# A change to a kernel

A Trainium2 kernel in raw Bass. Each change is traced through the code before it is run; then its result is given, and at the end why.

## The inputs

The reference program's inputs, by name, type and shape:

~~~text
x: float32 [6250, 256]
src: int32 [100000]
dst: int32 [100000]
edge_attr_64: float32 [100000, 64]
edge_type_6: int32 [100000]
edge_weight: float32 [100000]
node_type_3: int32 [6250]
L0_gnn_ln_g: float32 [256]
L0_gnn_ln_b: float32 [256]
L0_gnn_Wq: float32 [256, 256]
L0_gnn_bq: float32 [256]
L0_gnn_Wk: float32 [256, 256]
L0_gnn_bk: float32 [256]
L0_gnn_Wv: float32 [256, 256]
L0_gnn_bv: float32 [256]
L0_gnn_Wo: float32 [256, 256]
L0_gnn_bo: float32 [256]
L0_gnn_Wdk: float32 [256, 64]
L0_gnn_bdk: float32 [256]
L0_gnn_Wdv: float32 [256, 64]
L0_gnn_bdv: float32 [256]
L1_gnn_Wk: float32 [3, 256, 256]
L1_gnn_bk: float32 [3, 256]
L1_gnn_Wq: float32 [3, 256, 256]
L1_gnn_bq: float32 [3, 256]
L1_gnn_Wv: float32 [3, 256, 256]
L1_gnn_bv: float32 [3, 256]
L1_gnn_Wa: float32 [3, 256, 256]
L1_gnn_ba: float32 [3, 256]
L1_gnn_rel_pri: float32 [6, 4]
L1_gnn_rel_att: float32 [6, 4, 64, 64]
L1_gnn_rel_msg: float32 [6, 4, 64, 64]
L1_gnn_skip: float32 [3]
L1_gnn_ln_g: float32 [3, 256]
L1_gnn_ln_b: float32 [3, 256]
~~~

## The kernel

This version passes the check below. Parts that the changes do not touch are left out, as marked.

~~~python
from contextlib import ExitStack
import numpy as np
import concourse.bass as bass
from concourse import mybir
F32 = mybir.dt.float32
F32R = mybir.dt.float32r
BF16 = mybir.dt.bfloat16
I32 = mybir.dt.int32
ALU = mybir.AluOpType
ACT = mybir.ActivationFunctionType
AX = mybir.AxisListType.X
ds = bass.ds
P = 128
N, E, D, R = 6250, 100000, 256, 64
TYPES, RELS, HEADS = 3, 6, 4
DK = D // HEADS
# ... lines 17 to 31 left out
T0, T1 = 4, 3
CH0, CH1 = T0 * P, T1 * P
U = 8
# ... lines 35 to 37 left out
PARTS = 3
Q_ROW = PARTS * D + 2
# ... lines 40 to 46 left out
    def slot(self, depth):
        return self.off % depth
# ... lines 49 to 59 left out
def wait(eng, sem, item, lag=0, per=1, extra=0):
    value = item.count(lag, per, extra)
    if not (isinstance(value, int) and value <= 0):
        eng.wait_ge(sem, value)
# ... lines 64 to 70 left out
def run_stages(eng, n, stages, unroll):
    most = max(lag for lag, _ in stages)
# ... lines 73 to 87 left out
def run_chunks(eng, steps, stages):
    most = max(lag for lag, _ in stages)
    for s in range(2 * U):
        for lag, f in stages:
            if s >= lag:
                f(Item(s // U, s % U - lag, U))
    with eng.Fori(2, steps) as i:
        for u in range(U):
            for lag, f in stages:
                f(Item(i, u - lag, U))
    for e in range(most):
        for lag, f in stages:
            if e < lag:
                f(Item(steps, e - lag, U))
def halves(ap):
    return ap.rearrange("(c p) n -> p c n", p=P)
def build(nc, x, rec, edge_feat_t, node_type, w0, out):
    with ExitStack() as top:
# ... lines 106 to 123 left out
        acc_d = dram("acc1_table", [(SUBS + 1) * SEG, HEADS * (DK + 1)])
# ... lines 125 to 132 left out
        before = nc.snapshot_sems()
# ... lines 134 to 138 left out
        c.update(w1=w1, w1_loaded=w1_loaded)
# ... lines 140 to 145 left out
def prepare(nc, c):
# ... lines 147 to 149 left out
    with ExitStack() as ctx:
        def sb(name, shape, dt=F32):
            return ctx.enter_context(nc.sbuf_tensor(name, shape, dt))
# ... lines 153 to 201 left out
        filled = sem("prep_filled")
# ... lines 203 to 213 left out
        with nc.Block() as block:
            @block.sync
            def _(sp):
# ... lines 217 to 237 left out
            def _(pool):
# ... lines 239 to 246 left out
            def _(act):
                act.wait_ge(clipped, 1)
                act.wait_ge(filled, 1)
# ... lines 250 to 252 left out
            def _(pe):
# ... lines 254 to 278 left out
            def _(dve):
# ... lines 280 to 284 left out
                dve.memset(half_pi[:], float(np.pi) / 2).then_inc(filled, 1)
# ... lines 286 to 397 left out
                m0, m1 = CH0 // MINI, CH1 // MINI
# ... lines 399 to 411 left out
def nodes_0(nc, c):
# ... lines 413 to 415 left out
    with ExitStack() as ctx:
        def sb(name, shape, dt=F32):
            return ctx.enter_context(nc.sbuf_tensor(name, shape, dt))
        def ps(name, shape):
            return ctx.enter_context(nc.psum_tensor(name, shape, F32))
# ... lines 421 to 438 left out
        xnT_p = [ps(f"xnT_p{k}", [P, HALF, GROUP]) for k in range(2)]
        q_p = [ps(f"q_p{k}", [GROUP, D]) for k in range(2)]
        kv_p = [ps(f"kv_p{k}", [GROUP, 2 * D]) for k in range(2)]
# ... lines 442 to 455 left out
        with nc.Block() as block:
            @block.sync
            def _(sp):
# ... lines 459 to 486 left out
            def _(pool):
# ... lines 488 to 503 left out
            def _(act):
# ... lines 505 to 533 left out
                def first_part(it):
# ... lines 535 to 538 left out
                    act.copy(q_parts[k][0:GROUP, 0:D], q[k][:]).then_inc(q_first, 1)
                def second_part(it):
                    k = it.slot(4)
                    wait(act, q_left, it)
                    act.copy(q_parts[k][0:GROUP, D:2 * D], q_rest[k][:]).then_inc(q_second, 1)
# ... lines 544 to 546 left out
            def _(dve):
                def node_of(k):
                    return q_parts[k][:, PARTS * D:Q_ROW].bitcast(F32)
# ... lines 550 to 607 left out
            def _(pe):
# ... lines 609 to 629 left out
def edges_0(nc, c):
    sem, sems = c["sem"], c["sems"]
    w0 = c["w0"]
    with ExitStack() as ctx:
        def sb(name, shape, dt=F32):
            return ctx.enter_context(nc.sbuf_tensor(name, shape, dt))
        def ps(name, shape):
            return ctx.enter_context(nc.psum_tensor(name, shape, F32))
        LAST = 96
# ... lines 639 to 646 left out
        ones = sb("edge_ones", [LAST + 1 - R, CH0])
# ... lines 648 to 660 left out
        gates_p = [ps(f"gates_p{t}", [P, 2 * D]) for t in range(T0)]
        qe_p = ps("qe_p", [P, T0, D])
        hotT_p = ps("hotT_p", [GROUP, T0, P])
        sum_p = ps("sum_p", [GROUP, 2, D])
        w_loaded, filled = sem("w_edge_loaded"), sem("edge0_filled")
# ... lines 666 to 675 left out
        LOADS = 3
        def first_of(s):
            return q_blk[s][:, PARTS * D:Q_ROW].bitcast(F32)
        with nc.Block() as block:
            @block.sync
            def _(sp):
                sp.wait_ge(filled, 1)
# ... lines 683 to 685 left out
                steps = chunk_steps(sp, c["steps0"])
# ... lines 687 to 728 left out
                run_chunks(sp, steps, ((0, load), (5, store)))
                sp.wait_ge(stored, Item(steps, -1, U).count(per=16))
# ... lines 731 to 733 left out
            def _(pool):
                steps = chunk_steps(pool, c["steps0"])
                def gather(it):
                    k = it.slot(U)
                    wait_slot(pool, loaded, it, LOADS)
# ... lines 739 to 754 left out
                run_chunks(pool, steps, ((1, split_rest), (0, gather)))
            @block.scalar
            def _(act):
                steps = chunk_steps(act, c["steps0"])
                def split_lead(it):
                    k, s = it.slot(2), it.slot(U)
                    wait_slot(act, loaded, it, LOADS)
                    wait(act, gates_summed, it, 2, per=T0)
                    act.copy(parts[k][0:R, :], feat[s][:]).then_inc(lead_ready, 1)
                    act.copy(lead[k][0:R, :], feat[s][:]).then_inc(lead_ready, 1)
                def hot_out(it):
# ... lines 766 to 768 left out
                    act.copy(hotT[k][:], hotT_p[:]).then_inc(hotT_ready, 1)
# ... lines 770 to 780 left out
                run_chunks(act, steps, ((1, hot_out), (0, split_lead), (2, attn_silu), (1, gates_silu)))
            @block.vector
            def _(dve):
                dve.memset(w_raw[R:LAST + 1, :], 0.0).then_inc(filled, 1)
                dve.memset(ones[:], 1.0).then_inc(filled, 1)
                for k in range(U):
                    dve.memset(total[k][:], 0.0).then_inc(filled, 1)
                dve.wait_ge(filled, U + 2)
                for k in range(2):
                    dve.tensor_copy(lead[k][R:LAST + 1, :], ones[:])
# ... lines 791 to 799 left out
                steps = chunk_steps(dve, c["steps0"])
                def locate(it):
                    k, s = it.slot(2), it.slot(U)
                    wait_slot(dve, loaded, it, LOADS)
# ... lines 804 to 816 left out
                def q_times_k(it):
# ... lines 818 to 820 left out
                    dve.tensor_tensor(qk[k][:], qe_p[:], kv[s][:, :, 0:D], ALU.mult).then_inc(qk_ready, 1)
# ... lines 822 to 850 left out
                run_chunks(dve, steps, ((2, q_times_k), (0, locate), (2, scores), (0, one_hot), (2, weights),
                                        (3, add_total), (2, messages)))
            @block.tensor
            def _(pe):
                pe.wait_ge(w_ready, 1)
                steps = chunk_steps(pe, c["steps0"])
# ... lines 857 to 871 left out
                def q_of_edges(it):
# ... lines 873 to 875 left out
                    for t in range(T0):
                        for j in range(PARTS):
                            ins = pe.matmul(qe_p[:, t, :], hotT[k][:, t, :], q_blk[s][0:GROUP, j * D:(j + 1) * D],
                                            start=j == 0, stop=j == PARTS - 1)
# ... lines 880 to 888 left out
                run_chunks(pe, steps, ((3, sum_messages), (1, q_of_edges), (1, edge_gates), (0, turn)))
def nodes_1(nc, c):
# ... lines 891 to 894 left out
    with ExitStack() as ctx:
        def sb(name, shape, dt=F32):
            return ctx.enter_context(nc.sbuf_tensor(name, shape, dt))
        def ps(name, shape):
            return ctx.enter_context(nc.psum_tensor(name, shape, F32))
# ... lines 900 to 921 left out
        agg_p = ps("agg_out_p", [P, 2, D])
        hT_p = ps("hT_p", [P, HALF, P])
        kv_p = ps("kv1_p", [P, 2 * D])
        q_p = ps("q1_p", [P, 2, D])
        PAIRS = RELS // 2
        rel_p = [ps(f"rel_p{k}", [P, 2, D]) for k in range(PAIRS)]
# ... lines 928 to 943 left out
        def rounds(eng, sem_list, it, depth, per=16):
# ... lines 945 to 949 left out
        with nc.Block() as block:
            @block.sync
            def _(sp):
# ... lines 953 to 983 left out
            def _(pool):
# ... lines 985 to 1013 left out
            def _(act):
                act.copy(w_lead[:], w_raw[:]).then_inc(w_lead_ready, 1)
                act.wait_ge(scaled, RELS * HALF)
                act.copy(a_lead[:], a_raw[:]).then_inc(w_lead_ready, 1)
                def agg_out(it):
# ... lines 1019 to 1021 left out
                    act.copy(aggT[k][:], aggT_p).then_inc(aggT_ready, 1)
# ... lines 1023 to 1033 left out
                def h_lead(it):
# ... lines 1035 to 1037 left out
                    act.copy(hT_lead[k][:], hT_p[:]).then_inc(hT_lead_ready, 1)
                def q_lead(it):
# ... lines 1040 to 1042 left out
                    act.copy(qT_lead[k][:], qT_p).then_inc(qT_lead_ready, 1)
                def rel_out(it):
# ... lines 1045 to 1047 left out
                    for pair in range(1, PAIRS):
                        ins = act.copy(qrel[k][:, 2 * pair * D:2 * (pair + 1) * D],
# ... lines 1050 to 1053 left out
            def _(dve):
# ... lines 1055 to 1109 left out
                    wait(dve, qT_lead_ready, it)
                    wait(dve, rel_summed, it, 2)
                    dve.tensor_tensor(qT_rest[k][:], qT_p, qT_lead[k][:], ALU.subtract).then_inc(qT_split, 1)
                def rel_out(it):
                    k = it.slot(2)
                    wait(dve, rel_summed, it)
                    rounds(dve, rel_stored, it, 2)
                    dve.tensor_copy(qrel[k][:, 0:2 * D], rel_p[0][:].rearrange("n r d -> n (r d)")).then_inc(rel_dve, 1)
                run_stages(dve, BATCHES, ((6, q_rest), (2, residual), (3, scale), (4, h_rest), (5, kvq_out),
                                          (7, rel_out)), UN)
            @block.tensor
            def _(pe):
                kind = pe.alloc_register("weight_kind")
                def turn_agg(it):
                    k = it.slot(UN)
                    wait_slot(pe, gathered, it)
                    wait(pe, x1_ready, it, 1)
                    for j in range(HALF):
                        ins = pe.transpose(aggT_p[:, j, :], agg_xh[k][:, j * P:(j + 1) * P], c["ident"][:])
                    ins.then_inc(aggT_turned, 1)
                def out_project(it):
                    k = it.slot(2)
                    wait(pe, aggT_ready, it)
                    for j in range(HALF):
                        ins = pe.matmul(agg_p[:, 1, :], aggT[k][:, j, :], w_o[:, j, :],
                                        start=j == 0, stop=j == HALF - 1)
                    ins.then_inc(out_summed, 1)
                def turn_h(it):
                    k = it.slot(UN)
                    wait(pe, h1_ready, it)
                    wait(pe, hT_split, it, 1)
                    for j in range(HALF):
                        ins = pe.transpose(hT_p[:, j, :], h1[k][:, j * P:(j + 1) * P], c["ident"][:])
                    ins.then_inc(hT_turned, 1)
                def project(it):
                    k = it.slot(2)
                    pe.reg_load(kind, c["type_of"][0:1, ds(it.index, 1)])
                    t = pe.snap(kind, min_val=0, max_val=TYPES - 1)
                    wait(pe, hT_split, it)
                    if isinstance(it.i, int) and it.index == 0:
                        pe.wait_ge(w_ready, 2)
                    def sum_parts(dst, cols):
                        for a in range(HALF):
                            lead, rest = hT_lead[k][:, a, :], hT_rest[k][:, a, :]
                            row = ds(t * HALF + a, 1)
                            pe.matmul(dst, lead, w_lead[:, row, cols], start=a == 0, stop=False)
                            pe.matmul(dst, lead, w_rest[:, row, cols], start=False, stop=False)
                            ins = pe.matmul(dst, rest, w_lead[:, row, cols], start=False, stop=a == HALF - 1)
                        return ins
                    wait(pe, kv_ready, it, 1)
                    sum_parts(kv_p[:], slice(0, 2 * D)).then_inc(kv_summed, 1)
                    wait(pe, qT_split, it, 1)
                    sum_parts(q_p[:, 0, :], slice(2 * D, 3 * D)).then_inc(q_summed, 1)
                def turn_q(it):
                    wait(pe, q_ready, it)
                    for j in range(HALF):
                        ins = pe.transpose(qT_p[:, j, :], q[it.slot(2)][:, j * P:(j + 1) * P], c["ident"][:])
                    ins.then_inc(qT_turned, 1)
                def relate(it):
                    k = it.slot(2)
                    wait(pe, qT_split, it)
                    wait(pe, rel_act, it, 1)
                    wait(pe, rel_dve, it, 1)
                    for pair in range(PAIRS):
                        rels = slice(2 * pair, 2 * pair + 2)
                        for a in range(HALF):
                            dst = rel_p[pair][:, :, a * P:(a + 1) * P]
                            pe.matmul(dst, qT_lead[k][:, a, :], a_lead[:, a, rels, :], start=True, stop=False)
                            pe.matmul(dst, qT_lead[k][:, a, :], a_rest[:, a, rels, :], start=False, stop=False)
                            ins = pe.matmul(dst, qT_rest[k][:, a, :], a_lead[:, a, rels, :], start=False, stop=True)
                    ins.then_inc(rel_summed, 1)
                run_stages(pe, BATCHES, ((6, turn_q), (2, out_project), (4, turn_h), (5, project), (1, turn_agg),
                                         (7, relate)), UN)
def edges_1(nc, c):
    sem, sems = c["sem"], c["sems"]
    w0 = c["w0"]
    with ExitStack() as ctx:
        def sb(name, shape, dt=F32):
            return ctx.enter_context(nc.sbuf_tensor(name, shape, dt))
        def ps(name, shape, dt=F32):
# ... lines 1190 to 1195 stand in the diff
        par = [sb(f"par1{k}", [P, 3]) for k in range(U)]
        kv = [sb(f"kv1c{k}", [P, T1, 2 * D]) for k in range(U)]
        dist = [sb(f"dist{k}", [SEG, CH1]) for k in range(2)]
        mask = [sb(f"mask{k}", [SEG, CH1]) for k in range(4)]
        local = [sb(f"local1{k}", [P, T1]) for k in range(2)]
        hot = [sb(f"hot1{k}", [P, T1, SEG]) for k in range(U)]
        hotT = [sb(f"hotT1{k}", [SEG, CH1]) for k in range(4)]
        qk = [sb(f"qk1{k}", [P, T1, HEADS, DK]) for k in range(2)]
        score = [sb(f"score{k}", [P, T1, HEADS]) for k in range(4)]
        rest = [[sb(f"score_rest{k}{j}", [P, T1, HEADS]) for j in range(PARTS - 1)] for k in range(2)]
        parts = [sb(f"score_parts{k}", [P, T1, PARTS, HEADS], BF16) for k in range(2)]
        partsT = [sb(f"score_partsT{k}", [PARTS * HEADS, CH1], BF16) for k in range(2)]
        junk = [sb(f"masked_scores{k}", [SEG, HEADS, CH1]) for k in range(2)]
        top = [sb(f"top{k}", [SEG, HEADS]) for k in range(U)]
        old = [sb(f"old{k}", [SEG, HEADS]) for k in range(U)]
        peak = [sb(f"peak{k}", [SEG, HEADS]) for k in range(U)]
        drop = [sb(f"drop{k}", [SEG, HEADS]) for k in range(U)]
        fade = [sb(f"fade{k}", [SEG, HEADS]) for k in range(U)]
        diff = [sb(f"diff{k}", [P, T1, HEADS]) for k in range(2)]
        capped = [sb(f"capped{k}", [P, T1, HEADS]) for k in range(2)]
        wv = [sb(f"wv{k}", [P, T1, HEADS, DK + 1]) for k in range(2)]
        faded = [sb(f"faded{k}", [SEG, HEADS, DK + 1]) for k in range(2)]
        acc = [sb(f"acc{k}", [SEG, HEADS, DK + 1]) for k in range(U)]
        qe_p = ps("qe1_p", [P, 4, D])
        score_p = ps("score_p", [SEG, HEADS, CH1])
        partsT_p = ps("partsT_p", [PARTS * HEADS, CH1], BF16)
        peak_p = ps("peak_p", [P, T1, HEADS])
        sum_p = ps("sum1_p", [SEG, HEADS, DK + 1])
        const_loaded, filled = sem("edge1_consts"), sem("edge1_filled")
        loaded, gathered = sems("edge1_loaded", U), sems("kv1_gathered", U)
        dist_ready, mask_ready, local_ready, hot_ready, hotT_ready = sem("dist1"), sem("mask1"), sem("local1"), sem("hot1"), sem("hotT1")
        qe_ready, qk_ready, score_ready = sem("qe1"), sem("qk1"), sem("score1")
        split_ready = sem("score_split")
        partsT_turned, partsT_ready, spread_ready = sem("partsT_turned"), sem("partsT_ready"), sem("score_spread")
        top_ready, old_ready, peak_ready, drop_ready = sem("top_ready"), sem("old_ready"), sem("peak_ready"), sem("drop_ready")
        of_edge_ready, diff_ready, capped_ready = sem("peak_of_edge"), sem("diff_ready"), sem("capped_ready")
# ... lines 1232 to 1238 stand in the diff
                sp.dma_start(spread_head[:], w0["spread_head"]).then_inc(const_loaded, 16)
                steps = chunk_steps(sp, c["steps1"])
                blk, k_in, first, n, at, row, later, done = (sp.alloc_register(name + "1") for name in (
                    "blk", "k_in", "first", "n", "at", "row", "later", "done"))
                used = [sp.alloc_register(f"used1{k}") for k in range(U)]
                sp.reg_mov(blk, 0)
                sp.reg_mov(k_in, 0)
                def load(it):
                    k = it.slot(U)
                    b = sp.snap(blk, min_val=0, max_val=SUBS)
                    sp.reg_load((first, n), c["runs1"][0:1, ds(b, 1), :])
                    sp.reg_mul(at, k_in, CH1 // MINI)
                    sp.reg_add(at, at, first)
                    sp.reg_mul(at, at, MINI)
                    edge = sp.snap(at, min_val=0, max_val=EP - CH1)
                    sp.reg_alu(row, blk, SUBS - 1, ALU.min)
                    sub = sp.snap(row, min_val=0, max_val=SUBS - 1)
                    sp.reg_alu(later, k_in, 1, ALU.min)
                    flag = sp.snap(later, min_val=0, max_val=1)
                    wait(sp, acc_ready, it, U)
                    sp.sem_inc(held, 1)
                    sp.dma_start(rec[k][:], c["rec_d"][ds(edge, CH1), :].rearrange("(p t) f -> p t f", t=T1)
                                 ).then_inc(loaded[k], 16)
                    sp.dma_start(qrel[k][:], c["qrel_d"][ds(sub * SEG, SEG), :]).then_inc(loaded[k], 16)
                    sp.dma_start(key[k][:], c["key_d"][:, ds(edge, CH1)].to_broadcast([SEG, CH1])
                                 ).then_inc(loaded[k], 16)
                    sp.dma_start(par[k][:], w0["par1"][ds(flag * P, P), ds(sub * 3, 3)]).then_inc(loaded[k], 16)
                    sp.reg_mov(used[k], blk)
                    sp.reg_add(k_in, k_in, 1)
                    sp.reg_alu(done, k_in, n, ALU.is_ge)
                    sp.reg_add(blk, blk, done)
                    sp.reg_alu(blk, blk, SUBS, ALU.min)
                    sp.reg_alu(done, 1, done, ALU.subtract)
                    sp.reg_mul(k_in, k_in, done)
                def store(it):
                    k = it.slot(U)
                    b = sp.snap(used[k], min_val=0, max_val=SUBS)
                    wait(sp, acc_ready, it)
                    sp.sem_inc(held, 1)
                    wait(sp, stored, it, 1, per=16)
                    sp.sem_inc(held, 1)
                    sp.dma_start(c["acc_d"][ds(b * SEG, SEG), :], acc[k][:].rearrange("s h e -> s (h e)")
                                 ).then_inc(stored, 16)
                run_chunks(sp, steps, ((0, load), (6, store)))
                sp.wait_ge(stored, Item(steps, -1, U).count(per=16))
# ... lines 1284 to 1290 stand in the diff
                    wait(pool, summed, it, U)
                    pool.sem_inc(held, 1)
                    for t in range(T1):
                        ins = pool.tensor_scalar(hot[it.slot(U)][:, t, :], c["iota"][:],
                                                 local[it.slot(2)][:, t:t + 1], None, ALU.is_equal)
                    ins.then_inc(hot_ready, 1)
                def gather(it):
                    k = it.slot(U)
                    wait_slot(pool, loaded, it, LOADS)
                    pool.sem_inc(held, 1)
                    wait(pool, wv_ready, it, U)
                    pool.sem_inc(held, 1)
                    for t in range(T1):
                        pool.indirect_dma_start(
                            kv[k][:, t, :], None, c["kv1_d"],
                            bass.IndirectOffsetOnAxis(ap=rec[k][:, t, 0:1].bitcast(I32), axis=0)
                        ).then_inc(gathered[k], 16)
                def fade_acc(it):
                    s, last = it.slot(U), it.prev().slot(U)
                    hold(pool, held, fade_ready, it.count())
                    wait(pool, acc_ready, it, 1)
                    pool.sem_inc(held, 1)
                    pool.tensor_tensor(faded[it.slot(2)][:], acc[last][:], fade[s][:].rearrange(
                        "s (h o) -> s h o", o=1).to_broadcast([SEG, HEADS, DK + 1]), ALU.mult).then_inc(faded_ready, 1)
                run_chunks(pool, steps, ((5, fade_acc), (1, one_hot), (0, gather)))
            @block.scalar
            def _(act):
                steps = chunk_steps(act, c["steps1"])
                def distances(it):
                    s = it.slot(U)
                    wait_slot(act, loaded, it, LOADS)
                    wait(act, hotT_ready, it, 2)
                    act.activation(dist[it.slot(2)][:].rearrange("s (t p) -> s t p", p=P),
                                   key[s][:].rearrange("s (p t) -> s t p", t=T1), ACT.Abs,
                                   bias=par[s][0:SEG, 0:1]).then_inc(dist_ready, 1)
                def transposed_hot(it):
                    wait(act, dist_ready, it)
                    wait(act, of_edge_ready, it, 4)
                    wait(act, mask_ready, it, 4)
                    act.activation(hotT[it.slot(4)][:], dist[it.slot(2)][:], ACT.Relu, bias=c["one"][0:SEG, :],
                                   scale=-1.0).then_inc(hotT_ready, 1)
                def masks(it):
                    k = it.slot(4)
                    wait(act, hotT_ready, it)
                    wait(act, top_ready, it, 4, per=HEADS)
                    act.activation(mask[k][:], hotT[k][:], ACT.Identity, bias=c["minus_big"][0:SEG, :],
                                   scale=BIG).then_inc(mask_ready, 1)
                def weights(it):
                    k, s = it.slot(2), it.slot(U)
                    wait(act, capped_ready, it)
                    wait(act, summed, it, 2)
                    act.activation(wv[k][:, :, :, DK], capped[k][:], ACT.Exp).then_inc(weight_ready, 1)
                    wait(act, drop_ready, it)
                    wait(act, faded_ready, it, U)
                    act.activation(fade[s][:], drop[s][:], ACT.Exp).then_inc(fade_ready, 1)
                    wait(act, weight_ready, it)
                    wait_slot(act, gathered, it, T1)
                    for t in range(T1):
                        for h in range(HEADS):
                            ins = act.activation(wv[k][:, t, h, 0:DK], kv[s][:, t, D + h * DK:D + (h + 1) * DK],
                                                 ACT.Copy, scale=wv[k][:, t, h, DK:DK + 1])
                    ins.then_inc(wv_ready, 1)
                def partsT_out(it):
                    wait(act, partsT_turned, it)
                    wait(act, spread_ready, it, 2)
                    act.copy(partsT[it.slot(2)][:], partsT_p[:]).then_inc(partsT_ready, 1)
                run_chunks(act, steps, ((1, transposed_hot), (2, masks), (0, distances), (4, weights), (2, partsT_out)))
            @block.vector
            def _(dve):
# ... lines 1360 to 1367 stand in the diff
                    wait_slot(dve, loaded, it, LOADS)
                    wait(dve, hot_ready, it, 2)
                    dve.tensor_scalar(local[it.slot(2)][:], rec[s][:, :, 2], par[s][:, 1:2], None,
                                      ALU.subtract).then_inc(local_ready, 1)
                def q_times_k(it):
                    k, s = it.slot(2), it.slot(U)
                    wait(dve, qe_ready, it)
                    wait_slot(dve, gathered, it, T1)
                    wait(dve, score_ready, it, 2)
                    dve.tensor_tensor(qk[k][:].rearrange("p t h e -> p t (h e)"), qe_p[:, 0:T1, :], kv[s][:, :, 0:D],
                                      ALU.mult).then_inc(qk_ready, 1)
                def scores(it):
                    wait(dve, qk_ready, it)
                    wait(dve, diff_ready, it, 4)
                    dve.tensor_reduce(score[it.slot(4)][:], qk[it.slot(2)][:], AX, ALU.add).then_inc(score_ready, 1)
                def lead_part(j):
                    def f(it):
                        k = it.slot(2)
                        if j == 0:
                            wait(dve, score_ready, it)
                            wait(dve, partsT_turned, it, 2)
                        else:
                            dve.wait_ge(split_ready, it.count(1, 4, 2 * j))
                        src = score[it.slot(4)] if j == 0 else rest[k][j - 1]
                        dve.tensor_copy(parts[k][:, :, j, :], src[:]).then_inc(split_ready, 1)
                    return f
                def rest_part(j):
                    def f(it):
                        k = it.slot(2)
                        dve.wait_ge(split_ready, it.count(1, 4, 2 * j + 1))
                        src = score[it.slot(4)] if j == 0 else rest[k][j - 1]
                        if j == 0:
                            dve.tensor_tensor(rest[k][0][:], src[:], parts[k][:, :, j, :],
                                              ALU.subtract).then_inc(split_ready, 1)
                        else:
                            dve.tensor_tensor(parts[k][:, :, j + 1, :], src[:], parts[k][:, :, j, :],
                                              ALU.subtract).then_inc(split_ready, 1)
                    return f
                def maxima(h):
                    def f(it):
                        k, s = it.slot(2), it.slot(U)
                        if h == 0:
                            wait(dve, spread_ready, it)
                            dve.sem_inc(held, 1)
                            wait(dve, mask_ready, it)
                            dve.sem_inc(held, 1)
                            wait(dve, top_ready, it, 2, per=HEADS)
                            dve.sem_inc(held, 1)
                            wait(dve, peak_ready, it, U)
                            dve.sem_inc(held, 1)
                        dve.tensor_tensor_reduce(junk[k][:, h, :], score_p[:, h, :], mask[it.slot(4)][:], 1.0, -BIG,
                                                 ALU.add, ALU.max, top[s][:, h:h + 1]).then_inc(top_ready, 1)
                    return f
                def old_peak(it):
                    s = it.slot(U)
                    wait(dve, drop_ready, it, U)
                    wait(dve, peak_ready, it, 1)
                    dve.tensor_scalar(old[s][:], peak[it.prev().slot(U)][:], par[s][0:SEG, 2:3], None,
                                      ALU.add).then_inc(old_ready, 1)
                def new_peak(it):
                    s = it.slot(U)
                    wait(dve, old_ready, it)
                    wait(dve, top_ready, it, per=HEADS)
                    wait(dve, of_edge_ready, it, U)
                    dve.scalar_tensor_tensor(peak[s][:], top[s][:], FLOOR, old[s][:], ALU.max,
                                             ALU.max).then_inc(peak_ready, 1)
                def peak_drop(it):
                    s = it.slot(U)
                    wait(dve, peak_ready, it)
                    wait(dve, fade_ready, it, U)
                    dve.tensor_tensor(drop[s][:], old[s][:], peak[s][:], ALU.subtract).then_inc(drop_ready, 1)
                def below_peak(it):
                    wait(dve, of_edge_ready, it)
                    wait(dve, capped_ready, it, 2)
                    dve.tensor_tensor(diff[it.slot(2)][:], score[it.slot(4)][:], peak_p[:],
                                      ALU.subtract).then_inc(diff_ready, 1)
                def cap(it):
                    wait(dve, diff_ready, it)
                    wait(dve, weight_ready, it, 2)
                    dve.tensor_scalar(capped[it.slot(2)][:], diff[it.slot(2)][:], 0.0, None,
                                      ALU.min).then_inc(capped_ready, 1)
                def add_acc(it):
                    wait(dve, summed, it)
                    wait(dve, faded_ready, it)
                    wait(dve, stored, it, U, per=16)
                    dve.tensor_tensor(acc[it.slot(U)][:], faded[it.slot(2)][:], sum_p[:], ALU.add).then_inc(acc_ready, 1)
                run_chunks(dve, steps, ((2, q_times_k), (4, below_peak), (2, scores), (4, cap), (0, locate),
                                        (3, maxima(0)), (2, lead_part(0)), (3, maxima(1)), (2, rest_part(0)),
                                        (3, maxima(2)), (2, lead_part(1)), (3, maxima(3)), (2, rest_part(1)),
                                        (3, old_peak), (5, add_acc), (3, new_peak), (3, peak_drop)))
# ... lines 1458 to 1464 stand in the diff
                    wait(pe, hotT_ready, it)
                    wait(pe, qk_ready, it, 1)
# ... lines 1467 to 1472 stand in the diff
                    wait(pe, partsT_ready, it, 1)
                    for t in range(T1):
                        ins = pe.transpose(partsT_p[:, t * P:(t + 1) * P],
                                           parts[k][:, t].rearrange("p j h -> p (j h)"), identity[:])
                    ins.then_inc(partsT_turned, 1)
                def spread(it):
                    k = it.slot(2)
                    wait(pe, partsT_ready, it)
                    wait(pe, top_ready, it, 1, per=HEADS)
                    for h in range(HEADS):
                        for t in range(T1):
                            cols = slice(t * P, (t + 1) * P)
                            ins = pe.matmul(score_p[:, h, cols], spread_head[:, h, :], partsT[k][:, cols],
                                            start=True, stop=True)
                    ins.then_inc(spread_ready, 1)
                def peaks_of_edges(it):
                    k = it.slot(4)
                    wait(pe, peak_ready, it)
                    wait(pe, diff_ready, it, 1)
                    for t in range(T1):
                        ins = pe.matmul(peak_p[:, t, :], hotT[k][:, t * P:(t + 1) * P], peak[it.slot(U)][:],
                                        start=True, stop=True)
                    ins.then_inc(of_edge_ready, 1)
                def sum_values(it):
                    k, s = it.slot(2), it.slot(U)
                    wait(pe, wv_ready, it)
                    wait(pe, hot_ready, it)
                    wait(pe, acc_ready, it, 1)
                    for t in range(T1):
# ... lines 1502 to 1508 stand in the diff
    w0 = c["w0"]
    UN = 4
    KINDS = TYPES * HALF
    ROW = HEADS * (DK + 1)
    with ExitStack() as ctx:
        def sb(name, shape, dt=F32):
            return ctx.enter_context(nc.sbuf_tensor(name, shape, dt))
        def ps(name, shape):
            return ctx.enter_context(nc.psum_tensor(name, shape, F32))
        m_rel = sb("m_rel", [P, RELS, HALF, P])
        w_raw, w_a = sb("w_a_raw", [P, KINDS, D]), sb("w_a", [P, KINDS, D])
        typed = sb("typed", [P, TYPES, 3 * D])
        skip, gain, keep_h = sb("skip", [P, TYPES]), sb("gain", [P, TYPES]), sb("keep_h", [P, TYPES])
        who_in = [sb(f"who_in_o{k}", [P, 2], I32) for k in range(UN)]
        who_out = [sb(f"who_out_o{k}", [P, 2], I32) for k in range(UN)]
        acc = [sb(f"acc_in{k}", [P, RELS * ROW]) for k in range(UN)]
        x1h1 = [sb(f"x1h1_o{k}", [P, 2 * D]) for k in range(UN)]
        x1, h1 = [t[:, 0:D] for t in x1h1], [t[:, D:2 * D] for t in x1h1]
        stay = [sb(f"stay{k}", [P, 1]) for k in range(UN)]
        base = [sb(f"base{k}", [P, D]) for k in range(UN)]
        other = [sb(f"other{k}", [P, D]) for k in range(UN)]
        under = [sb(f"under{k}", [P, D]) for k in range(UN)]
        mass = [sb(f"mass_o{k}", [P, RELS * HEADS]) for k in range(2)]
        inv = [sb(f"inv{k}", [P, RELS * HEADS]) for k in range(2)]
        here = [sb(f"here{k}", [P, RELS]) for k in range(2)]
        count = [sb(f"count{k}", [P, 1]) for k in range(UN)]
        most = [sb(f"count_or_one{k}", [P, 1]) for k in range(UN)]
        per_rel = [sb(f"per_rel{k}", [P, 1]) for k in range(UN)]
        present = [sb(f"present{k}", [P, 1]) for k in range(UN)]
        absent = [sb(f"absent{k}", [P, 1]) for k in range(UN)]
        mean = [sb(f"mean{k}", [P, RELS, D]) for k in range(2)]
        meanT = [sb(f"meanT{k}", [P, RELS, HALF, P]) for k in range(2)]
        tT = [sb(f"tT{k}", [P, HALF, P]) for k in range(2)]
        mixed = [sb(f"mixed{k}", [P, D]) for k in range(UN)]
        stat = [sb(f"stat_o{k}", [P, 6]) for k in range(UN)]
        mv = [sb(f"mv_o{k}", [P, 2]) for k in range(UN)]
        std = [sb(f"std_o{k}", [P, 1]) for k in range(UN)]
        rstd = [sb(f"rstd_o{k}", [P, 1]) for k in range(UN)]
        rstd_here = [sb(f"rstd_here{k}", [P, 1]) for k in range(UN)]
        shift = [sb(f"shift_o{k}", [P, 1]) for k in range(UN)]
        normed = [sb(f"normed{k}", [P, D]) for k in range(UN)]
        res = [sb(f"res{k}", [P, D]) for k in range(UN)]
        PAIRS = RELS // 2
        meanT_p = [ps(f"meanT_p{k}", [P, 2, HALF, P]) for k in range(PAIRS)]
        tT_p = ps("tT_p", [P, HALF, P])
        trans_p = ps("trans_p", [P, D])
        w_loaded, gain_ready, w_ready = sem("w_out_loaded"), sem("gain_ready"), sem("w_out_ready")
        who_in_loaded, who_out_loaded = sems("who_in_o_loaded", UN), sems("who_out_o_loaded", UN)
        x_loaded, gathered = sems("x1h1_loaded", UN), sems("acc_gathered", UN)
        mass_ready, inv_ready, here_ready, count_ready = sem("mass_o"), sem("inv_o"), sem("here_o"), sem("count_o")
        most_ready, per_rel_ready, present_ready = sem("most_o"), sem("per_rel"), sem("present_o")
        mean_ready, meanT_turned, meanT_ready = sem("mean_o"), sem("meanT_turned"), sem("meanT_ready")
        tT_summed, tT_ready, trans_summed = sem("tT_summed"), sem("tT_ready"), sem("trans_summed")
        stay_ready, base_ready, other_ready, under_ready = sem("stay_o"), sem("base_o"), sem("other_o"), sem("under_o")
        mixed_ready, stat_ready, var_ready, std_ready = sem("mixed_o"), sem("stat_o"), sem("var_o"), sem("std_o")
        rstd_ready, here_scaled, shift_ready, normed_ready = sem("rstd_o"), sem("rstd_here"), sem("shift_o"), sem("normed_o")
        scaled_ready, res_ready = sem("scaled_o"), sem("res_o")
        stored, held = sems("out_stored", UN), sem("out_held")
        WEIGHTS = 4
        acc_rows = c["acc_d"].rearrange("(n r) f -> n (r f)", r=RELS)[0:NP, :]
        def rounds(eng, sem_list, it):
            if not (isinstance(it.i, int) and it.index < UN):
                eng.wait_ge(sem_list[it.slot(UN)], it.round(0) * 16)
        def of_heads(k):
            return acc[k][:].rearrange("n (m e) -> n m e", e=DK + 1)
        def type_of(eng, reg, it):
            eng.reg_load(reg, c["type_of"][0:1, ds(it.index, 1)])
            return eng.snap(reg, min_val=0, max_val=TYPES - 1)
        with nc.Block() as block:
            @block.sync
            def _(sp):
                for dst, src in ((m_rel[:], w0["m_rel"]), (w_raw[:], w0["w_a"].rearrange("(a p) n -> p a n", p=P)),
                                 (typed[:].rearrange("p t n -> p (t n)"),
                                  w0["typed"].rearrange("t (o n) -> o (t n)", o=1).to_broadcast([P, TYPES * 3 * D])),
                                 (skip[:], w0["skip"].to_broadcast([P, TYPES]))):
                    sp.dma_start(dst, src).then_inc(w_loaded, 16)
                def load_in(it):
                    k = it.slot(UN)
                    rows = ds(it.index * P, P)
                    rounds(sp, gathered, it)
# ... lines 1589 to 1606 left out
            def _(pool):
# ... lines 1608 to 1644 left out
            def _(act):
                act.wait_ge(w_loaded, 16 * WEIGHTS)
                act.activation(gain[:], skip[:], ACT.Sigmoid).then_inc(gain_ready, 1)
                def mean_out(it):
                    k = it.slot(2)
                    wait(act, tT_summed, it, 2)
                    for pair in range(PAIRS):
                        act.wait_ge(meanT_turned, it.count(1, PAIRS, pair + 1))
                        act.copy(meanT[k][:, 2 * pair:2 * pair + 2], meanT_p[pair][:]).then_inc(meanT_ready, 1)
                def sum_out(it):
# ... lines 1655 to 1657 left out
                    act.copy(tT[k][:], tT_p[:]).then_inc(tT_ready, 1)
# ... lines 1659 to 1671 left out
            def _(dve):
# ... lines 1673 to 1683 left out
                def masses(it):
# ... lines 1685 to 1690 left out
                    dve.tensor_scalar(here[k][:], of_heads(s)[:, ::HEADS, DK], 0.5, None, ALU.is_gt).then_inc(here_ready, 1)
# ... lines 1692 to 1699 left out
                def means(it):
# ... lines 1701 to 1704 left out
                    dve.tensor_tensor(mean[k][:].rearrange("n r (h e) -> n (r h) e", e=DK), of_heads(s)[:, :, 0:DK],
                                      inv[k][:].rearrange("n (m o) -> n m o", o=1).to_broadcast(
                                          [P, RELS * HEADS, DK]), ALU.mult).then_inc(mean_ready, 1)
# ... lines 1708 to 1793 left out
            def _(pe):
# ... lines 1795 to 1827 left out
def device_arrays(a):
# ... lines 1829 to 1835 left out
    rec[:, 0] = padded(f("src").astype(np.int32, copy=False), EP)
    rec[:, 1] = padded(f("dst").astype(np.int32, copy=False), EP, RELS * N)
    rec[:, 2] = padded(f("edge_type_6").astype(np.int32, copy=False), EP)
# ... lines 1839 to 1841 left out
    for h in range(HEADS):
# ... lines 1843 to 1851 left out
    spread_head = np.zeros((PARTS, HEADS, HEADS, SEG), np.float32)
    for h in range(HEADS):
        spread_head[:, h, h, :] = 1.0
    return {
# ... lines 1856 to 1858 left out
        "node_type": padded(f("node_type_3").astype(np.int32, copy=False), NP)[None, :],
# ... lines 1860 to 1869 left out
        "ahead": np.ascontiguousarray(np.stack([np.tri(GROUP, k=-1).T, np.ones((GROUP, GROUP))], 1).astype(np.float32)),
# ... lines 1871 to 1882 left out
        "spread_head": spread_head.reshape(PARTS * HEADS, HEADS, SEG).astype(mybir.dt.np(BF16)),
# ... lines 1884 to 1900 left out
~~~

## The check

Each version is built for the chip and then run in the instruction-level simulator with its race detector on. The run must end, and the outputs must be finite and agree with the reference within bounds. A version can fail by a data race, a semaphore race, a deadlock, NaN or inf, wrong values, a read of memory that it has not written, or a refusal by the build. The simulator fills memory that was never written with NaN and refuses most reads of bytes that still belong to an earlier tile.

## Change 1, to the kernel above

~~~diff
--- before.py
+++ after.py
@@ -1190,6 +1190,8 @@
             return ctx.enter_context(nc.psum_tensor(name, shape, dt))
         spread_head = sb("spread_head", [HEADS * PARTS, HEADS, SEG], BF16)
         identity = sb("ident_bf16", [P, P], BF16)
+        WARM = 6
+        ones = sb("warm_ones", [P, D], BF16)
         rec = [sb(f"rec1{k}", [P, T1, 4]) for k in range(U)]
         key = [sb(f"key{k}", [SEG, CH1]) for k in range(U)]
         qrel = [sb(f"qrel1{k}", [SEG, D]) for k in range(U)]
@@ -1232,7 +1234,7 @@
         weight_ready, fade_ready, wv_ready = sem("weight1"), sem("fade_ready"), sem("wv_ready")
         summed, faded_ready, acc_ready = sem("wv_summed"), sem("faded_ready"), sem("acc_ready")
         stored, held = sem("acc_stored"), sem("edge1_held")
-        LOADS = 4
+        LOADS, FILLS = 4, U + 2
         with nc.Block() as block:
             @block.sync
             def _(sp):
@@ -1284,7 +1286,7 @@
                 sp.sem_inc(held, 1)
             @block.gpsimd
             def _(pool):
-                pool.wait_ge(filled, U + 1)
+                pool.wait_ge(filled, FILLS)
                 steps = chunk_steps(pool, c["steps1"])
                 def one_hot(it):
                     hold(pool, held, local_ready, it.count())
@@ -1360,8 +1362,9 @@
                 for k in range(U):
                     dve.memset(peak[k][:], 0.0)
                     dve.memset(acc[k][:], 0.0).then_inc(filled, 1)
+                dve.memset(ones[:], 1.0).then_inc(filled, 1)
                 dve.tensor_copy(identity[:], c["ident"][:]).then_inc(filled, 1)
-                dve.wait_ge(filled, U + 1)
+                dve.wait_ge(filled, FILLS)
                 steps = chunk_steps(dve, c["steps1"])
                 def locate(it):
                     s = it.slot(U)
@@ -1458,7 +1461,7 @@
             @block.tensor
             def _(pe):
                 pe.wait_ge(const_loaded, 16)
-                pe.wait_ge(filled, U + 1)
+                pe.wait_ge(filled, FILLS)
                 steps = chunk_steps(pe, c["steps1"])
                 def q_of_edges(it):
                     k, s = it.slot(4), it.slot(U)
@@ -1467,6 +1470,9 @@
                     for t in range(T1):
                         ins = pe.matmul(qe_p[:, t, :], hotT[k][:, t * P:(t + 1) * P], qrel[s][:], start=True, stop=True)
                     ins.then_inc(qe_ready, 1)
+                def keep_warm(it):
+                    for _ in range(WARM):
+                        pe.matmul(qe_p[:, T1, :], identity[:], ones[:], start=True, stop=True)
                 def turn_parts(it):
                     k = it.slot(2)
                     wait(pe, split_ready, it, per=4)
@@ -1502,7 +1508,7 @@
                         ins = pe.matmul(sum_p[:], hot[s][:, t, :], wv[k][:, t].rearrange("p h e -> p (h e)"),
                                         start=t == 0, stop=t == T1 - 1)
                     ins.then_inc(summed, 1)
-                run_chunks(pe, steps, ((5, sum_values), (1, q_of_edges), (2, turn_parts), (3, peaks_of_edges),
+                run_chunks(pe, steps, ((5, sum_values), (1, q_of_edges), (0, keep_warm), (2, turn_parts), (3, peaks_of_edges),
                                        (2, spread)))
 def nodes_out(nc, c):
     sem, sems = c["sem"], c["sems"]
~~~

### Trace

1. The diff, hunk by hunk.
 - Adds `WARM = 6` and the SBUF tensor `ones`, named `warm_ones`, [128, 256] BF16.
 - `LOADS = 4` becomes `LOADS, FILLS = 4, U + 2`.
 - The GpSimd wait on `filled` goes from `U + 1` to `FILLS`.
 - DVE gains `dve.memset(ones[:], 1.0).then_inc(filled, 1)`, and its wait becomes `FILLS`.
 - The PE wait on `filled` becomes `FILLS`.
 - Adds `keep_warm`: six matmuls into `qe_p[:, T1, :]`, with no wait and no increment.
 - The PE stage list gains `(0, keep_warm)` right after `(1, q_of_edges)`.

2. SBUF growth. `ones` takes 256 * 2 = 512 bytes per partition. The total cannot be formed from the printed lines, and the growth is small. The name `warm_ones` differs from `edge_ones`, so the names do not collide.

3. The count on `filled`. Could `FILLS = 10` be unreachable? With `U = 8`, the loop over `acc` gives 8, `memset(ones)` gives 1 and `tensor_copy(identity)` gives 1, so the total is 10. The old value of 9 was 8 plus 1, which agrees. Pool, DVE and PE all wait for the full 10. No increment comes later than those ten, so each wait is met only when all of them are complete. DVE waits only after it has issued all ten, so no cycle forms here.

4. First reads of `ones` and `identity`. `keep_warm(0)` runs at s = 0 as the first matmul on PE, since every other stage has a lag of at least 1. Is `ones` written by then? `pe.wait_ge(filled, FILLS)` requires all ten increments, including the memset's and the identity copy's. All 128 partitions and all 256 columns of `ones` are covered by `ones[:]`. This closes.

5. Legality of the matmul. The stationary `identity[:]` is [128, 128] BF16, the moving `ones[:]` is [128, 256] BF16, and the output `qe_p[:, 3, :]` is [128, 256] fp32, or 1024 bytes. The tensor `qe_p` is `[P, 4, D]`, so index `T1 = 3` is inside it. Per partition `qe_p` is 4 * 256 * 4 = 4096 bytes, which is two banks: t = 0 and 1 in the first, t = 2 and 3 in the second. The output sits at bytes 3072 to 4095, inside one bank, provided the tensor starts on a bank boundary. The four-slot shape and `q_of_edges`'s 1 KiB outputs are consistent with that start. In any case slots 2 and 3 are neighbours.

6. Accumulation bits. Each warm matmul has `start=True`, which the Trainium skill (PSUM page) says clears the written-bits of the whole 2 KiB bank on the quadrants written. Could that spoil an open group in slot t = 2? `q_of_edges` uses `start=True, stop=True` for each t, so no partial sum is open there, and only bits are cleared, not data. The values in slot 2 survive, and slot 3 is read by nobody. No wrong sum follows.

7. PE against PE. `q_of_edges` and `keep_warm` write the same bank in program order. The TensorE page states that matmuls start and complete in program order, and both use full-array tiles, so no row-tile collision arises.

8. PE against DVE on the second bank. The reader is `dve.tensor_tensor(..., qe_p[:, 0:T1, :], kv[s][:, :, 0:D], ALU.mult)`, which covers t = 0, 1 and 2, and t = 2 lies in the bank of slot 3. Its only wait toward PE for this tensor is `wait(dve, qe_ready, it)`. Is `keep_warm` ordered before or after this read?
 - s = 0: `keep_warm(0)` only. No reader exists yet, because the first `qe_ready` comes later on the same queue.
 - s = 1: `q_of_edges(0)` waits on `hotT_ready`, then its last matmul raises `qe_ready` to 1. `keep_warm(1)` follows at once with six 256-column matmuls.
 - DVE: `q_times_k(0)` is the first stage of its s = 2 and waits for `qe_ready` of 1, the three gathers, and nothing later from PE.
 The increment belongs to an instruction before `keep_warm(1)`, so it says nothing of the six matmuls. They may be running while DVE reads.

9. The other direction. Does PE wait for the read before `keep_warm`? `wait(pe, qk_ready, it, 1)` stands in `q_of_edges`, ahead of the write. At s = 1, item 0, it is for the previous item and asks nothing. At s = 2, `q_of_edges(1)` waits for `qk_ready` of 1, so `q_times_k(0)` has finished before the next pair of writes. That closes `q_times_k(0)` against `keep_warm(2)`, but not against `keep_warm(1)`. `keep_warm` itself holds no wait.

10. A middle trip, s = 17. `q_of_edges(16)` waits until `q_times_k(15)` is complete and then raises `qe_ready` to 17. `keep_warm(17)` starts immediately. `q_times_k(16)` may start when `qe_ready` reaches 17. The pair is open again, and it repeats for every item. When DVE is already parked on `qe_ready`, its read begins during the warm matmuls. The last pass of the loop has the same pair; the drain adds no `keep_warm`, since `e < 0` never holds.

11. Does the disjointness of slots 2 and 3 save it? The bytes do not overlap. The PSUM page says a TensorE write and a VectorE access to one bank and quadrant at the same time collide, even at disjoint columns, and that the guard must be by bank. Both accesses span all 128 partitions, so every quadrant is shared. The suspicion stands.

12. Other neighbours. `turn_parts`, `peaks_of_edges` and `spread` write their own tensors behind their own waits, and `keep_warm` only delays them. No semaphore is added to the loop, so its increments and the waits on them are unchanged and no new deadlock edge appears.

13. Weighing. Setup, operand legality, bounds and accumulation bits all close. What remains is the warm write into the second bank of `qe_p` beside DVE's read of slot 2, with no semaphore in either direction from item 0 onward. Missing order is certain; actual overlap depends on DVE's timing. The forecast is a PSUM bank conflict reported as a data race, with a pass possible only if the detector looks at bytes alone.

Verdict before the run: it fails with a data race (chance of passing: 17 in 100).

### Result

The version failed with a data race.

~~~text
PsumBankConflict: PSUM bank conflict (core 0): DVE READ(qe1_p) and the earlier PE WRITE(qe1_p) both use PSUM bank 1, partitions 0-31, and nothing orders them: the earlier instruction is PE instruction #8399 and engine DVE is only synchronized with PE instructions through #8393.
Prior Instruction I-14613 :  PE Matmult out=[dt.float32@qe1_p_set+768:[[1024, 128], [1, 256]]] in=[dt.bfloat16@warm_ones_set:[[256, 128], [1, 256]], dt.bfloat16@ident_bf16_set:[[128, 128], [1, 128]]] start_tensor_calc=True stop_tensor_calc=True tile_size=(128, 128) tile_position=(0, 0) 
Current Instruction I-13231 : DVE TensorTensor wait:S[kv1_gathered0]>=48 out=[dt.float32@qk10_set:[[768, 128], [1, 768]]] in=[dt.float32@qe1_p_set:[[1024, 128], [1, 768]], dt.float32@kv1c0_set:[[1536, 128], [512, 3], [1, 256]]] op=AluOpType.mult  update:S[qk1]++1
~~~

## Trying a fix

Step 8 found it. PE #8399 writes `qe1_p_set+768`, slot 3, in bank 1; DVE, released by `qe_ready`, knows PE only through #8393, six matmuls earlier, matching `WARM = 6`. The warm writes must follow the previous read and precede that increment, so stage order and a wait are mended.

~~~diff
--- before.py
+++ after.py
@@ -1472,4 +1472,5 @@
                     ins.then_inc(qe_ready, 1)
                 def keep_warm(it):
+                    wait(pe, qk_ready, it, 2)
                     for _ in range(WARM):
                         pe.matmul(qe_p[:, T1, :], identity[:], ones[:], start=True, stop=True)
@@ -1509,5 +1510,5 @@
                                         start=t == 0, stop=t == T1 - 1)
                     ins.then_inc(summed, 1)
-                run_chunks(pe, steps, ((5, sum_values), (1, q_of_edges), (0, keep_warm), (2, turn_parts), (3, peaks_of_edges),
+                run_chunks(pe, steps, ((5, sum_values), (0, keep_warm), (1, q_of_edges), (2, turn_parts), (3, peaks_of_edges),
                                        (2, spread)))
 def nodes_out(nc, c):
~~~

At step s, `keep_warm` waits for the read of item s - 2, and `q_of_edges` of item s - 1 then raises `qe_ready` behind all six matmuls, so the next read follows them. The new wait asks the count that `q_of_edges` asks anyway, so no deadlock edge appears; the queue only meets it earlier. No tensor or semaphore is added. The remaining risk is a fault outside this bank that the first one hid. Chance of passing: 93 in 100.

The patched version passed the check.

The run confirms that stage order and wait together order both sides of the bank; neither was run alone, and the patched version was not run on a chip. `Item.count` stands in left-out lines, so that the two waits ask the same count is read from its use in `wait` and from the lags. It cures the fault: all six matmuls remain, behind the read of item s - 2 and ahead of the next `qe_ready`. Given up is their overlap with DVE's read, and `qe_ready` now stands behind them. By the printed lines no other tensor needs the same mending.

## Why change 1 failed

The rule is the Trainium skill's PSUM page, which guards by bank and quadrant, disjoint columns included; the message applies it. Before the change slot 3 was unused. `qe_ready` sat on the last PE write to the bank, and `wait(pe, qk_ready, it, 1)` held the next write behind the read. A chip would be harmed whenever the accesses overlap: that page measured wrong data and status 1004.

The trace in hindsight. The forecast was right. Steps 8 and 11 decided it, and both hold; step 10's "it repeats for every item" goes too far, since the last item's `q_of_edges` runs in the drain, where no `keep_warm` follows it. Step 5 rested on an assumed bank-boundary start; the message's bank 1 with offset +768 fits it. Step 13 left open whether the detector looks at bytes alone; the result settles that it does not, since columns 768 to 1023 and 0 to 767 are disjoint. The message names a lack of order; whether the two would actually overlap in time on a chip was not run. The patched version closes both directions that steps 8 and 9 had separated.

To carry over. When filler matmuls are put into a spare slot of a PSUM tensor, work out which bank the slot shares, and check that every other engine's access to that bank, in any 32-partition quadrant that the filler writes, is ordered with the filler in both directions; an increment issued before the filler does not cover it.
